# A change to a kernel

A Trainium2 kernel in raw Bass. Each change is traced through the code before it is run; then its result is given, and at the end why.

## The inputs

The reference program's inputs, by name, type and shape:

~~~text
L0_attn_a_x: float32 [16, 512, 128]
L0_attn_a_Wqkv: float32 [128, 384]
L0_attn_a_Wproj: float32 [128, 128]
L0_attn_b_norm_g: float32 [128]
L0_attn_b_norm_b: float32 [128]
L0_attn_b_Wq: float32 [128, 1024]
L0_attn_b_Wkv: float32 [128, 2048]
L0_attn_b_q_scale: float32 [64]
L0_attn_b_k_scale: float32 [64]
L0_attn_b_null_kv: float32 [16, 4, 64]
L0_attn_b_Wout: float32 [1024, 128]
L0_ffn_W_r: float32 [128, 128]
L0_ffn_W_k: float32 [128, 128]
L0_ffn_W_v: float32 [128, 128]
L0_ffn_mu_r: float32 [128]
L0_ffn_mu_k: float32 [128]
~~~

## The kernel

This version passes the check below. Parts that the changes do not touch are left out, as marked.

~~~python
from contextlib import ExitStack
import math
import concourse.bass as bass
from concourse import mybir
F32 = mybir.dt.float32
F16 = mybir.dt.float16
BF16 = mybir.dt.bfloat16
I32 = mybir.dt.int32
ALU = mybir.AluOpType
ACT = mybir.ActivationFunctionType
AX = mybir.AxisListType
P = 128
D = 128
H = 16
DA = D // H
DB = 64
NN = 2
STRIDE = 64
EPS = 1e-5
WS = 64.0
# ... lines 21 to 27 stand in the diff
    NS, S, _ = x.shape
    T = S // P
    NG = S // STRIDE // 2
# ... lines 31 to 37 stand in the diff
            return ctx.enter_context(nc.sbuf_tensor(name, shape, dt))
        def sem(name):
            return ctx.enter_context(nc.semaphore(name))
        def bank(name, dt=F32):
            return ctx.enter_context(nc.psum_tensor(name, [P, 512], dt))
        SA, TA, OA = bank("scores_a"), bank("turned_a"), bank("out_a")
        SC, TR, OB = bank("scores_b"), [bank("turned_b0"), bank("turned_b1")], [bank("out_b0"), bank("out_b1")]
        PROJ_A = [TA, OA]
        PROJ_B = [SC, TR[0], TR[1]]
# ... lines 47 to 60 left out
        ka4 = half(front_space, 0, 2 * S)
        qa4 = half(front_space, 2 * S, 4 * S)
        ht = half(front_space, 4 * S, 5 * S)
        prob_a = front_space[:, 4 * S:5 * S]
        pth_a = half(front_space, 5 * S, 6 * S)
        ptl_a = half(front_space, 6 * S, 7 * S)
        raw = scratch[:].rearrange("p (n s) -> p n s", s=S)
        nh = half(split_space, 0, 2 * S).rearrange("p (a b) s -> p a b s", a=2)
# ... lines 69 to 73 left out
        qst = stack_space[:].rearrange("p (h s) -> p h s", h=H)
        sbias = scratch[:, 0:2 * S].rearrange("p (n s) -> p n s", s=S)
        prob = scratch[:, 2 * S:4 * S].rearrange("p (n s) -> p n s", s=S)
        pth = half(scratch, 4 * S, 11 * S // 2)
        ptl = half(scratch, 11 * S // 2, 7 * S)
        ob = split_space[:, 0:H * DB].rearrange("p (h d) -> p h d", h=H)
# ... lines 80 to 86 stand in the diff
        alibi = sb("alibi", [P, H, S])
        null_i = sb("null_i", [P, T, NN], I32)
        null_f = sb("null_f", [P, T, NN])
        alibi_null = sb("alibi_null", [P, T, NN, H])
# ... lines 91 to 122 left out
        qm = sb("qm", [P, 2, H, P], F16)
# ... lines 124 to 129 left out
        gmin = sb("gmin", [P, H])
        amin = sb("amin", [P, H])
        abias = sb("abias", [P, 2, H])
# ... lines 133 to 139 left out
        kh = sb("kh", [P, H, S], F16)
        kl = sb("kl", [P, H, S], F16)
        vbh = sb("vbh", [P, T, H, DB], F16)
        vbl = sb("vbl", [P, T, H, DB], F16)
        snb = sb("snb", [P, 2, NN, H])
        nmin = sb("nmin", [P, H])
        bmin = sb("bmin", [P, 2, H])
        bden = sb("bden", [P, 2, H])
# ... lines 148 to 185 left out
        a_masked = sem("a_masked")
# ... lines 187 to 191 left out
        a_filled = sem("a_filled")
        a_read = sem("a_read")
        a_bias = sem("a_bias")
        a_exp = sem("a_exp")
        a_turned = sem("a_turned")
        a_pthi = sem("a_pthi")
        a_ptlo = sem("a_ptlo")
        a_pv = sem("a_pv")
# ... lines 200 to 209 left out
        b_proj = sem("b_proj")
        b_raw = sem("b_raw")
        b_sq = sem("b_sq")
# ... lines 213 to 219 left out
        b_nlo = sem("b_nlo")
# ... lines 221 to 223 left out
        b_filled = sem("b_filled")
        b_read = sem("b_read")
        b_biased = sem("b_biased")
        b_exp = sem("b_exp")
# ... lines 228 to 267 left out
        FR = Stream("front", front_space, [SA, TA, OA])
        BK = Stream("back", scratch, [SC, TR[0], TR[1]])
        last_sem = BK.f_done
        xh_a, xl_a = [FR.xn[:].rearrange("p t d -> p (t d)").bitcast(F16)[:, j * S:(j + 1) * S] for j in range(2)]
        xqh, xql = [BK.xn[:].rearrange("p t d -> p (t d)").bitcast(F16)[:, j * S:(j + 1) * S] for j in range(2)]
# ... lines 273 to 279 stand in the diff
                    slots.insert(len(slots) - 1, ("turn_glob", i - 1))
                if i >= 1:
                    units = units[0:3] + [("turn_out", i - 1)] + units[3:4] + [("y", i - 1)] + units[4:]
                slots += units
            return slots + [("turn_glob", T - 1), None, None, ("turn_out", T - 1), ("y", T - 1)]
# ... lines 285 to 291 stand in the diff
                         [("turn_out", (i - 1, 1))] + u[5:6] + [("y", i - 1)] + u[6:])
                slots += u
            return slots + [None, None, ("turn_null", T - 1), None, None, None,
                            ("turn_out", (T - 1, 0)), ("turn_out", (T - 1, 1)), ("y", T - 1)]
        SLOTS_A, SLOTS_B = slots_a(), slots_b()
        def filled(slots, what):
            return sum(s is not None for s in slots[:slots.index(what) + 1])
# ... lines 299 to 310 left out
        def unit(slots, n):
            kind, u = at(slots, n)
            return u if kind == "unit" else None
        A0 = 17
        AM = A0 + 3 * len(SLOTS_A)
        NF = AM + 11
        K0, V0, FK0, Q0 = 6, 14, 18, 24
        GAP = 6
        FQ0 = Q0 + 11
# ... lines 320 to 322 left out
        def weight_front(n):
            if n < 6:
                return 1.0
            if n < A0:
                return 1.2
            if n >= AM:
# ... lines 329 to 335 stand in the diff
                return 1.1
            if n < V0:
                return 1.5
            if n < Q0:
# ... lines 340 to 342 left out
            if n < FQ0:
                return 1.2
            if n < B0:
                return 2.0
            if n >= BM:
# ... lines 348 to 354 stand in the diff
            for n in range(count):
                places.append((so_far + weight(n) / 2) / total)
# ... lines 357 to 367 left out
            def wait(s, n):
                if n > 0:
                    eng.wait_ge(s, n)
            return wait
        def copy(o, i, **kw):
            return nc.scalar.activation(o, i, ACT.Copy, **kw)
        def product(o, ah, al, bh, bl, first=True, last=True):
            nc.tensor.matmul(o, ah, bh, start=first, stop=False, skip_group_check=True)
            nc.tensor.matmul(o, al, bh, start=False, stop=False, skip_group_check=True)
            return nc.tensor.matmul(o, ah, bl, start=False, stop=last, skip_group_check=True)
# ... lines 378 to 380 left out
            def done(self, ins):
                ins.then_inc(self.s, 1)
                self.n += 1
                self.eng.wait_ge(self.s, self.n)
        with nc.Block() as block:
            @block.sync
            def _(sp):
# ... lines 388 to 408 left out
            def _(pool):
                g = nc.gpsimd
                n = [0]
                def done(ins):
                    ins.then_inc(pool_setup, 1)
                    n[0] += 1
                    pool.wait_ge(pool_setup, n[0])
                done(g.memset(ident[:], 0.0))
# ... lines 417 to 429 stand in the diff
                done(g.memset(head_sum[:], 0.0))
                for j in range(2):
                    done(g.memset(head_sum[j * DB:j * DB + DB, H - 2 + j:96 + H - 2:H], 1.0))
                pool.wait_ge(alibi_ready, 1)
                g.affine_select(out=alibi[:, :, S - P:S], in_=alibi[:, :, S - P:S], compare_op=ALU.is_ge, fill=MASKED,
                                base=0, pattern=[[0, H], [-1, P]], channel_multiplier=1).then_inc(pool_ready, 1)
            @block.tensor
            def _(pe):
# ... lines 438 to 443 left out
                pe.transpose(TA[:, 0:NN * H], nkd[:], ident[0:NN * H, 0:NN * H]).then_inc(nulls_turned, 1)
# ... lines 445 to 448 left out
            def _(act):
                n = [0]
                def done(ins):
                    ins.then_inc(act_setup, 1)
                    n[0] += 1
                    act.wait_ge(act_setup, n[0])
# ... lines 455 to 466 left out
            def _(v):
                n = [0]
                def done(ins):
                    ins.then_inc(vec_setup, 1)
                    n[0] += 1
                    v.wait_ge(vec_setup, n[0])
# ... lines 473 to 554 left out
        def streams(order, seq, first=False):
# ... lines 556 to 563 left out
            with nc.Block() as block:
                @block.sync
                def _(sp):
                    wait = waits(sp)
                    def front(n):
                        if n == AM:
                            wait(a_added, T)
                            nxt = x[1] if first else x[(seq + 2) % NS]
                            sp.dma_start(x_in[:], nxt.rearrange("(t p) d -> p t d", p=P)).then_inc(x_loaded, 16)
# ... lines 573 to 579 stand in the diff
                                wait(b_nlo, m)
                                for j in range(2):
                                    for (src, tile, half) in (((nh, qst, 0), (nl, qst, 1)) if kind else
                                                              ((nh, kh, 0), (nh, kh, 1), (nl, kl, 0), (nl, kl, 1))):
                                        sp.dma_start(
                                            tile[half * DB:half * DB + DB, 4 * pair + j:4 * pair + j + 3:2, :],
                                            src[j * DB:j * DB + DB, pair % 2, :, :]).then_inc(b_spread[pair % 2], 16)
# ... lines 587 to 595 left out
                def _(pool):
                    wait = waits(pool)
# ... lines 598 to 613 stand in the diff
                                nc.gpsimd.tensor_tensor(nl[:, (a // 2) % 2, a % 2, :], raw[:, a % 8, :],
                                                        nh[:, (a // 2) % 2, a % 2, :], ALU.subtract).then_inc(b_nlo, 1)
                    run(front, back)
                @block.tensor
                def _(pe):
# ... lines 619 to 624 left out
                    def mix(st, k, n):
# ... lines 626 to 636 left out
                        if n == 9:
                            wait(st.f_ka, 1)
                            for t in range(T):
                                ins = pe.matmul(b0[:, t * P:(t + 1) * P], st.ka[:, t * P:(t + 1) * P], wft[:, 2, :],
# ... lines 641 to 656 stand in the diff
                        ng = 2 * (i - 1)
                        v = SA[:, 0:ng * H].rearrange("p (g h) -> p g h", h=H)
                        wait(a_masked, GR * (i + 1))
                        for h in range(H):
                            ins = pe.matmul(v[:, :, h], qm[:, i % 2, h, :], ka4[:, h // GR, 0:ng * STRIDE:STRIDE],
# ... lines 662 to 689 stand in the diff
                                    vgl[v, :, :].rearrange("p h d -> p (h d)"), first=False).then_inc(a_out, 1)
                    def front(n):
                        if n == 3:
                            turn_x(FR, 1, FR.xn, SA)
# ... lines 694 to 755 left out
                    def b_qk(a):
# ... lines 757 to 760 left out
                        product(PROJ_B[j % 3][:], wbh[:, kind, b * P:(b + 1) * P], wbl[:, kind, b * P:(b + 1) * P],
                                xs[0][:], xs[1][:]).then_inc(b_proj, 1)
# ... lines 763 to 774 left out
                    def b_nullsc(i):
                        for h in range(H):
                            o = SC[:, h:h + H + 1:H]
                            q = qst[:, h, i * P:(i + 1) * P]
                            pe.matmul(o, q, nkh[:, h:h + H + 1:H], start=True, stop=False, skip_group_check=True)
# ... lines 780 to 812 stand in the diff
                                product(OB[k][:], pnh[:], pnl[:], nvbh[:, hs, :].rearrange("p h d -> p (h d)"),
                                        nvbl[:, hs, :].rearrange("p h d -> p (h d)"), first=False).then_inc(b_out, 1)
# ... lines 815 to 880 left out
                def _(act):
# ... lines 882 to 904 left out
                    def front(n):
                        if n == 1:
                            root(FR, 1)
                        if n == 4:
                            wait(FR.turned, 1)
                            copy(xh_a[:], SA[:]).then_inc(xh_ready, 1)
                        if 6 <= n < 14:
# ... lines 912 to 914 left out
                            copy(ht[:, a % 2, :], PROJ_A[a % 2][:]).then_inc(a_hi, 1)
                        if n == 15:
                            wait(va_proj, 1)
                            copy(vah[:, :, :, 0:DA].rearrange("p t h d -> p (t h) d"),
                                 SA[:].rearrange("p (t d) -> p t d", d=DA)).then_inc(va_hi, 1)
                        if A0 <= n < AM:
                            slot, sub = (n - A0) // 3, (n - A0) % 3
                            kind, arg = at(SLOTS_A, slot)
# ... lines 923 to 932 stand in the diff
                                    wait(a_filled, filled(SLOTS_A, (kind, arg)))
                                    wait(a_out, arg - 2)
                                    copy(pgh[0:ng * H, :], SA[0:ng * H, 0:P]).then_inc(a_ghi, 1)
                                if kind == "turn_out":
# ... lines 937 to 954 stand in the diff
                        if n >= AM:
                            mix(FR, 2, n - AM)
                    def b_root(kind):
                        wait(b_clamped, kind + 1)
                        order.done(act.activation(rn[:], rn[:], ACT.Ln, scale=256.0))
                        act.activation(rn[:], rn[:], ACT.Exp, scale=-0.5, bias=epsb[0:96, 1:2]).then_inc(b_rn, 1)
                    def b_his(a):
                        wait(b_norm, a + 1)
# ... lines 963 to 975 stand in the diff
                        copy(vbh[:, t, 8 * hf:8 * hf + 8, :].rearrange("p h d -> p (h d)"),
                             PROJ_B[(a + 8) % 3][:]).then_inc(vb_hi, 1)
                    def back(n):
                        if n == 1:
                            root(BK, 1)
                        if n == 4:
                            root(BK, 2)
                            wait(BK.turned, 1)
                            copy(xh_b[:], TR[0][:]).then_inc(b_xh, 1)
                        if n == 7:
                            wait(BK.turned, 2)
# ... lines 987 to 1001 stand in the diff
                            b_his(8 + 2 * (n - FQ0 - 1))
                            b_his(8 + 2 * (n - FQ0 - 1) + 1)
                        if B0 <= n < BM:
                            slot = n - B0
# ... lines 1006 to 1012 stand in the diff
                            if kind == "turn_null":
                                wait(b_filled, filled(SLOTS_B, (kind, arg)))
                                wait(b_out, 2 * arg)
                                copy(pnh[:], SC[0:NN * H, 0:P]).then_inc(b_nhi2, 1)
                            if kind == "turn_out":
                                i, j = arg
                                wait(b_filled, filled(SLOTS_B, (kind, arg)))
# ... lines 1020 to 1033 stand in the diff
                        if n >= BM:
                            mix(BK, 3, n - BM)
                    run(front, back)
                @block.vector
                def _(v):
# ... lines 1039 to 1055 left out
                    def mix(st, k, n, src, dst, free):
# ... lines 1057 to 1062 left out
                        if n == 5:
                            wait(st.f_xt, 1)
                            wait(st.ln_ready, k + 1)
                            for j in (1, 0):
                                done(v.tensor_scalar(st.prev[:], st.xt[:, 0:S], colx[:, 1 + j:2 + j], None, ALU.mult))
                                v.scalar_tensor_tensor(out=st.mixed[:, j, :], in0=st.xt[:, 1:1 + S], scalar=cols[:, 4 + j:5 + j],
                                                       in1=st.prev[:], op0=ALU.mult, op1=ALU.add).then_inc(st.f_mixed, 1)
                                wait(st.f_mixed, 2 - j)
                        if n == 7:
                            wait(st.f_e, 1)
                            v.tensor_scalar(st.ez[:], st.ez[:], 1e18, 1.0, ALU.min, ALU.add).then_inc(st.f_e1, 1)
                            wait(st.f_relu, 1)
                            v.scalar_tensor_tensor(out=st.ka[:], in0=b1[:], scalar=0.0, in1=st.kr[:],
                                                   op0=ALU.max, op1=ALU.mult).then_inc(st.f_ka, 1)
                        if n == 10:
                            wait(st.f_gate, 1)
                            wait(st.f_v, 1)
                            done(v.tensor_tensor(st.gv[:], b0[:], st.gate[:], ALU.mult))
                            free()
# ... lines 1082 to 1101 stand in the diff
                    def a_gmin(i):
                        ng = 2 * (i - 1)
                        wait(a_gt, i - 2)
                        wait(a_filled, filled(SLOTS_A, ("glob", i)))
                        v.tensor_scalar(sgs[:, 0:ng * H], SA[:, 0:ng * H], C_A, None, ALU.mult).then_inc(a_read, 1)
                        wait(a_read, misc(SLOTS_A, ("glob", i)))
                        done(v.tensor_reduce(gmin[:], sgs[:, 0:ng * H].rearrange("p (g h) -> p h g", h=H), AX.X, ALU.min))
                    def a_norm(i):
# ... lines 1110 to 1116 stand in the diff
                        done(v.reciprocal(rden_a[:], o[:, :, DA]))
                        v.tensor_tensor(oa[:].rearrange("p (h d) -> p h d", d=DA), o[:, :, 0:DA],
                                        rden_a[:].unsqueeze(2).broadcast_to([P, H, DA]), ALU.mult).then_inc(a_normed, 1)
                    def front(n):
# ... lines 1121 to 1126 left out
                        if n == 5:
                            wait(xh_ready, 1)
                            v.tensor_tensor(xl_a[:], SA[:], xh_a[:], ALU.subtract).then_inc(xl_ready, 1)
# ... lines 1130 to 1134 left out
                        if 7 <= n < 15:
# ... lines 1136 to 1139 left out
                            v.scalar_tensor_tensor(out=dst[:, grp, :], in0=ht[:, a % 2, :], scalar=lo_rows[:, kind:kind + 1],
                                                   in1=PROJ_A[a % 2][:], op0=ALU.mult, op1=ALU.add).then_inc(a_stacked, 1)
                        if n == 16:
                            wait(va_hi, 1)
                            v.tensor_tensor(val[:, :, :, 0:DA].rearrange("p t h d -> p (t h) d"),
                                            SA[:].rearrange("p (t d) -> p t d", d=DA),
                                            vah[:, :, :, 0:DA].rearrange("p t h d -> p (t h) d"), ALU.subtract).then_inc(va_ready, 1)
                            wait(vg_proj, 1)
                            one = blk[0:NG * H, :].unsqueeze(2).broadcast_to([NG * H, H, DA])
                            done(v.scalar_tensor_tensor(out=vgt[:], in0=OA[0:NG * H, 0:D].rearrange("p (h d) -> p h d", d=DA),
                                                        scalar=1.0 / WS, in1=one, op0=ALU.mult, op1=ALU.mult))
                            done(v.tensor_copy(vgh[:, :, 0:DA], vgt[:]))
                            v.tensor_tensor(vgl[:, :, 0:DA], vgt[:], vgh[:, :, 0:DA], ALU.subtract).then_inc(vg_ready, 1)
                        if A0 <= n < AM:
                            slot, sub = (n - A0) // 3, (n - A0) % 3
# ... lines 1155 to 1167 stand in the diff
                                    a_min(arg)
                                if kind == "glob":
                                    a_gmin(arg)
                                if kind == "y":
                                    wait(a_filled, filled(SLOTS_A, (kind, arg)))
                                    v.tensor_tensor(x_a[:, arg, :], SA[:, 0:D], x_in[:, arg, :], ALU.add).then_inc(a_added, 1)
# ... lines 1174 to 1179 left out
                        if n == AM:
                            wait(a_added, T)
                        if n >= AM:
                            mix(FR, 2, n - AM, x_a, x_f, (lambda: wait(b_added, T)) if has_back else (lambda: None))
                    def b_rsplit(kind):
                        wait(b_rn, kind + 1)
                        if kind:
                            wait(b_fan, 8)
# ... lines 1188 to 1193 stand in the diff
                        scale = cols[:, 3:4] if a < 8 else colx[:, 0:1]
                        v.scalar_tensor_tensor(out=raw[:, a % 8, :], in0=OB[a % 2][:], scalar=scale,
                                               in1=raw[:, a % 8, :], op0=ALU.mult, op1=ALU.mult).then_inc(b_norm, 1)
                    def b_vlo(a):
                        t, hf = a // 2, a % 2
                        wait(vb_hi, a + 1)
                        v.tensor_tensor(vbl[:, t, 8 * hf:8 * hf + 8, :].rearrange("p h d -> p (h d)"), PROJ_B[(a + 8) % 3][:],
                                        vbh[:, t, 8 * hf:8 * hf + 8, :].rearrange("p h d -> p (h d)"),
                                        ALU.subtract).then_inc(vb_lo, 1)
                    def b_nullbias(i):
                        wait(b_filled, filled(SLOTS_B, ("null", i)))
                        v.tensor_tensor(snb[:, i % 2].rearrange("p n h -> p (n h)"), SC[:, 0:NN * H],
                                        alibi_null[:, i].rearrange("p n h -> p (n h)"), ALU.add).then_inc(b_read, 1)
# ... lines 1207 to 1222 stand in the diff
                        done(v.tensor_tensor(den[:], bden[:, i % 2, :], pn[:, 0:H], ALU.add))
                        done(v.tensor_tensor(den[:], den[:], pn[:, H:2 * H], ALU.add))
                        done(v.reciprocal(rden_b[:], den[:]))
                        for k in range(2):
                            wait(b_out, 2 * i + k + 1)
                            hs = slice(k * OBH, (k + 1) * OBH)
                            v.tensor_tensor(ob[:, hs, :], OB[k][:].rearrange("p (h d) -> p h d", d=DB),
                                            rden_b[:, hs].unsqueeze(2).broadcast_to([P, OBH, DB]), ALU.mult).then_inc(b_normed, 1)
                    def back(n):
# ... lines 1232 to 1238 left out
                        if n == 5:
                            ln_apply(BK, 2, BK.xn, xn2)
                            wait(b_xh, 1)
                            v.tensor_tensor(xl_b[:], TR[0][:], xh_b[:], ALU.subtract).then_inc(b_xl, 1)
# ... lines 1243 to 1248 stand in the diff
                                wait(xq_lo, 1)
                                wait(b_rns, kind)
                                v.tensor_scalar(rn[:], OB[0][0:96, :], 4.096e-21, None, ALU.max).then_inc(b_clamped, 1)
# ... lines 1252 to 1255 left out
                        if FK0 < n <= FK0 + 8:
                            b_norms(n - FK0 - 1)
                        if FQ0 <= n < FQ0 + 4:
                            b_norms(8 + 2 * (n - FQ0))
                            b_norms(8 + 2 * (n - FQ0) + 1)
                        if B0 <= n < BM:
# ... lines 1262 to 1274 stand in the diff
                                                    snb[:, i % 2], ALU.subtract).then_inc(b_nt, 1)
                            if kind == "null":
                                b_nullbias(arg)
                            if kind == "y":
                                wait(b_filled, filled(SLOTS_B, (kind, arg)))
# ... lines 1280 to 1286 stand in the diff
                            if kind == "turn_null":
                                wait(b_nhi2, arg + 1)
                                v.tensor_tensor(pnl[:], SC[0:NN * H, 0:P], pnh[:], ALU.subtract).then_inc(b_read, 1)
                        if n == BM:
                            wait(b_added, T)
# ... lines 1292 to 1295 left out
        streams(FRONT_ONLY, None, first=True)
# ... lines 1297 to 1319 left out
~~~

## The check

Each version is built for the chip and then run in the instruction-level simulator with its race detector on. The run must end, and the outputs must be finite and agree with the reference within bounds. A version can fail by a data race, a semaphore race, a deadlock, NaN or inf, wrong values, a read of memory that it has not written, or a refusal by the build. The simulator fills memory that was never written with NaN and refuses most reads of bytes that still belong to an earlier tile.

## Change 1, to the kernel above

~~~diff
--- before.py
+++ after.py
@@ -21,7 +21,6 @@
 MASKED = 1e30
 REPS = 4
 GR = 4
-UA = H // 2
 OBH = 8
 def program(nc, x, a_wqkv, a_wproj, b_g, b_b, b_wq, b_wkv, b_qs, b_ks, b_nullkv, b_wout,
             f_wr, f_wk, f_wv, f_mur, f_muk, out):
@@ -31,7 +30,10 @@
     C_A = 1.0 / (WS * WS * math.sqrt(DA))
     start = 2.0 ** (-2.0 ** (-(math.log2(H) - 3)))
     slopes = [start * start ** h for h in range(H)]
-    NUA, NUB = T * UA, T * H
+    UNITS_A = [(i, h, n) for i in range(T) for n in (512 // (min(i + 1, 2) * P),) for h in range(0, H, n)]
+    UNITS_B = [(i, h, n) for i in range(T) for n in (max(512 // ((i + 1) * P), 1),) for h in range(0, H, n)]
+    def upto(units, i):
+        return sum(t <= i for t, _, _ in units)
     ctx = ExitStack()
     with ctx:
         def sb(name, shape, dt=F32):
@@ -80,7 +82,7 @@
         obt = split_space[:, H * DB:2 * H * DB].rearrange("p (c q) -> p c q", q=P)
         ident = sb("ident", [P, P])
         identb = sb("identb", [P, P], BF16)
-        mask_a = sb("mask_a", [P, 2, 2 * P], BF16)
+        mask_a = sb("mask_a", [P, 2 * P], BF16)
         lo_rows = sb("lo_rows", [P, 3])
         rowi = sb("rowi", [P, 4], I32)
         head_rows = sb("head_rows", [P, GR])
@@ -273,7 +275,7 @@
         def slots_a():
             slots = []
             for i in range(T):
-                units = [("unit", UA * i + k) for k in range(UA)]
+                units = [("unit", k) for k in range(upto(UNITS_A, i - 1), upto(UNITS_A, i))]
                 if i >= 2:
                     slots.append(("glob", i))
                 if i >= 3:
@@ -285,7 +287,7 @@
         def slots_b():
             slots = []
             for i in range(T):
-                u = [("unit", H * i + k) for k in range(H)]
+                u = [("unit", k) for k in range(upto(UNITS_B, i - 1), upto(UNITS_B, i))]
                 slots.append(("null", i))
                 if i >= 1:
                     u = (u[0:1] + [("turn_null", i - 1)] + u[1:4] + [("turn_out", (i - 1, 0))] + u[4:5] +
@@ -329,7 +331,7 @@
                 return 1.4
             kind, arg = at(SLOTS_A, (n - A0) // 3)
             if kind == "unit":
-                return 0.7 if arg < UA else 1.0
+                return 1.0
             return 0.3
         def weight_back(n):
             if n < K0:
@@ -348,7 +350,7 @@
                 return 1.5
             kind, arg = at(SLOTS_B, n - B0)
             if kind == "unit":
-                return (0.85, 0.95, 1.2, 1.45)[arg // H]
+                return (1.9, 1.6, 1.2, 1.45)[UNITS_B[arg][0]]
             return {"null": 1.5, "turn_null": 0.8, "turn_out": 1.2, "y": 2.5}.get(kind, 1.2)
         def placed(count, weight):
             total, so_far, places = sum(weight(n) for n in range(count)), 0, []
@@ -417,13 +419,12 @@
                 g.affine_select(out=ident[:], in_=ident[:], compare_op=ALU.not_equal, fill=1.0,
                                 base=0, pattern=[[-1, P]], channel_multiplier=1).then_inc(ident_ready, 1)
                 done(g.memset(mask_a[:], 0.0))
-                for hh in range(2):
-                    done(g.affine_select(out=mask_a[:, hh, 0:P], in_=mask_a[:, hh, 0:P], compare_op=ALU.is_gt,
-                                         fill=MASKED, base=0, pattern=[[1, P]], channel_multiplier=-1))
-                    done(g.affine_select(out=mask_a[:, hh, P:2 * P], in_=mask_a[:, hh, P:2 * P], compare_op=ALU.is_ge,
-                                         fill=MASKED, base=0, pattern=[[-1, P]], channel_multiplier=1))
-                    for k in range(0, P, STRIDE):
-                        done(g.memset(mask_a[:, hh, k:k + 1], 0.0))
+                done(g.affine_select(out=mask_a[:, 0:P], in_=mask_a[:, 0:P], compare_op=ALU.is_gt,
+                                     fill=MASKED, base=0, pattern=[[1, P]], channel_multiplier=-1))
+                done(g.affine_select(out=mask_a[:, P:2 * P], in_=mask_a[:, P:2 * P], compare_op=ALU.is_ge,
+                                     fill=MASKED, base=0, pattern=[[-1, P]], channel_multiplier=1))
+                for k in range(0, P, STRIDE):
+                    done(g.memset(mask_a[:, k:k + 1], 0.0))
                 done(g.iota(dist_i[:], pattern=[[-1, S]], base=S - P, channel_multiplier=1))
                 done(g.iota(null_i[:], pattern=[[P, T], [-1, NN]], base=NN, channel_multiplier=1))
                 g.iota(rowi[:], pattern=[[0, 4]], base=0, channel_multiplier=1).then_inc(iotas_ready, 1)
@@ -573,7 +574,7 @@
                     def back(n):
                         for kind in range(2):
                             for pair in range(4):
-                                if n != (FK0 + 4 + 2 * pair, FQ0 + 2 + pair)[kind]:
+                                if n != (FK0 + 3 + 2 * pair + 2 * (pair >= 2), FQ0 + 2 + pair)[kind]:
                                     continue
                                 m = kind * 8 + 2 * pair + 2
                                 wait(b_nhi, m)
@@ -598,16 +599,17 @@
                     def front(n):
                         for i in range(T):
                             for r in range(GR):
-                                if n != (15 if i == 0 else A0 + 3 * SLOTS_A.index(("unit", UA * (i - 1) + 1 + r)) + 1):
+                                if n != (15 if i == 0 else A0 + 3 * SLOTS_A.index(("unit", upto(UNITS_A, i - 2))) + 2 * r):
                                     continue
                                 wait(a_stacked, 8)
                                 if i >= 2:
-                                    wait(a_filled, filled(SLOTS_A, ("unit", UA * (i - 1) - 1)))
-                                nc.gpsimd.tensor_scalar(qm[:, i % 2, r:H:GR, :], qa4[:, :, i * P:(i + 1) * P],
-                                                        head_rows[:, r:r + 1], None, ALU.mult).then_inc(a_masked, 1)
+                                    wait(a_filled, filled(SLOTS_A, ("unit", upto(UNITS_A, i - 2) - 1)))
+                                nc.gpsimd.tensor_tensor(qm[:, i % 2, r:H:GR, :], qa4[:, :, i * P:(i + 1) * P],
+                                                        head_rows[:, r:r + 1].unsqueeze(2).broadcast_to([P, GR, P]),
+                                                        ALU.mult).then_inc(a_masked, 1)
                     def back(n):
                         for a in range(16):
-                            if n == (FK0 + 2 + a if a < 8 else FQ0 + 1 + (a - 8) // 2):
+                            if n == (FK0 + 2 + a + 2 * (a >= 4) if a < 8 else FQ0 + 1 + (a - 8) // 2):
                                 wait(b_nhi, a + 1)
                                 if a >= 4:
                                     wait(*spread(a // 2 - 2))
@@ -641,16 +643,15 @@
                                                 start=True, stop=True)
                             ins.then_inc(st.f_v, 1)
                     def a_sc(u):
-                        i, hp = u // UA, u % UA
-                        nk = min(i + 1, 2)
-                        if hp == 0:
+                        i, h0, nh = UNITS_A[u]
+                        w = min(i + 1, 2) * P
+                        if h0 == 0:
                             wait(a_masked, GR * (i + 1))
-                        pe.matmul(SA[:, 0:2 * nk * P], identb[:], mask_a[:, :, (2 - nk) * P:2 * P],
+                        pe.matmul(SA[:, 0:nh * w], identb[:], mask_a[:, 2 * P - w:2 * P].unsqueeze(1).broadcast_to([P, nh, w]),
                                   start=True, stop=False, skip_group_check=True)
-                        for hh in range(2):
-                            h = 2 * hp + hh
-                            ins = pe.matmul(SA[:, hh * nk * P:(hh + 1) * nk * P], qm[:, i % 2, h, :],
-                                            ka4[:, h // GR, (i + 1 - nk) * P:(i + 1) * P], start=False, stop=True,
+                        for j in range(nh):
+                            ins = pe.matmul(SA[:, j * w:(j + 1) * w], qm[:, i % 2, h0 + j, :],
+                                            ka4[:, (h0 + j) // GR, (i + 1) * P - w:(i + 1) * P], start=False, stop=True,
                                             skip_group_check=True)
                         return ins
                     def a_glob(i):
@@ -662,28 +663,27 @@
                                             start=True, stop=True)
                         return ins
                     def a_turn(u):
-                        nk = min(u // UA + 1, 2)
                         wait(a_exp, u + 1)
                         wait(a_ptlo, u)
-                        for c in range(2 * nk):
+                        for c in range(UNITS_A[u][2] * min(UNITS_A[u][0] + 1, 2)):
                             ins = pe.transpose(TA[:, c * P:(c + 1) * P], prob_a[:, c * P:(c + 1) * P], ident[:])
                         ins.then_inc(a_turned, 1)
                     def a_pvs(u):
-                        i, hp = u // UA, u % UA
+                        i, h0, nh = UNITS_A[u]
                         nk = min(i + 1, 2)
                         wait(a_ptlo, u + 1)
-                        if hp == 0:
+                        if h0 == 0:
                             wait(a_normed, i)
-                        for hh in range(2):
-                            h = 2 * hp + hh
+                        for j in range(nh):
+                            h = h0 + j
                             o = OA[:, h * (DA + 1):(h + 1) * (DA + 1)]
                             for c in range(nk):
                                 kt = i + 1 - nk + c
-                                s = slice((hh * nk + c) * P, (hh * nk + c + 1) * P)
+                                s = slice((j * nk + c) * P, (j * nk + c + 1) * P)
                                 ins = product(o, pth_a[:, u % 2, s], ptl_a[:, u % 2, s], vah[:, kt, h, :], val[:, kt, h, :],
-                                              first=(hp == 0 and hh == 0 and c == 0))
+                                              first=(h == 0 and c == 0))
                         ins.then_inc(a_pv, 1)
-                        if hp == UA - 1 and i >= 2:
+                        if h0 + nh == H and i >= 2:
                             wait(a_read, misc(SLOTS_A, ("turn_glob", i)))
                             v = slice(0, 2 * (i - 1) * H)
                             product(OA[:, 0:H * (DA + 1)], pgh[v, :], pgl[v, :], vgh[v, :, :].rearrange("p h d -> p (h d)"),
@@ -780,33 +780,39 @@
                             ins = pe.matmul(o, q, nkl[:, h:h + H + 1:H], start=False, stop=True, skip_group_check=True)
                         return ins
                     def b_sc(u):
-                        i, h = u // H, u % H
+                        i, h0, nh = UNITS_B[u]
                         w = (i + 1) * P
-                        q = qst[:, h, i * P:(i + 1) * P]
-                        pe.matmul(SC[:, 0:w], q, kh[:, h, 0:w], start=True, stop=False)
-                        return pe.matmul(SC[:, 0:w], q, kl[:, h, 0:w], start=False, stop=True)
+                        for j in range(nh):
+                            q = qst[:, h0 + j, i * P:(i + 1) * P]
+                            o = SC[:, j * w:(j + 1) * w]
+                            pe.matmul(o, q, kh[:, h0 + j, 0:w], start=True, stop=False, skip_group_check=True)
+                            ins = pe.matmul(o, q, kl[:, h0 + j, 0:w], start=False, stop=True, skip_group_check=True)
+                        return ins
                     def b_turn(u):
+                        i, h0, nh = UNITS_B[u]
                         wait(b_exp, u + 1)
                         wait(b_ptlo, u - 1)
-                        for c in range(u // H + 1):
+                        for c in range(nh * (i + 1)):
                             ins = pe.transpose(TR[u % 2][:, c * P:(c + 1) * P], prob[:, u % 2, c * P:(c + 1) * P], ident[:])
                         ins.then_inc(b_turned, 1)
                     def b_pvs(u):
-                        i, h = u // H, u % H
-                        k = h // OBH
+                        i, h0, nh = UNITS_B[u]
+                        k = h0 // OBH
                         wait(b_ptlo, u + 1)
-                        if h % OBH == 0:
+                        if h0 % OBH == 0:
                             if i >= 1:
                                 wait(b_normed, 2 * (i - 1) + k + 1)
                             else:
                                 wait(b_norm, 16)
-                        o = OB[k][:, (h % OBH) * DB:(h % OBH + 1) * DB]
-                        for c in range(i + 1):
-                            s = slice(c * P, (c + 1) * P)
-                            ins = product(o, pth[:, u % 3, s], ptl[:, u % 3, s], vbh[:, c, h, :], vbl[:, c, h, :],
-                                          first=(h % OBH == 0 and c == 0))
+                        for j in range(nh):
+                            h = h0 + j
+                            o = OB[k][:, (h % OBH) * DB:(h % OBH + 1) * DB]
+                            for c in range(i + 1):
+                                s = slice((j * (i + 1) + c) * P, (j * (i + 1) + c + 1) * P)
+                                ins = product(o, pth[:, u % 3, s], ptl[:, u % 3, s], vbh[:, c, h, :], vbl[:, c, h, :],
+                                              first=(h % OBH == 0 and c == 0))
                         ins.then_inc(b_pv, 1)
-                        if h == H - 1:
+                        if h0 + nh == H:
                             wait(b_read, misc(SLOTS_B, ("turn_null", i)))
                             for k in range(2):
                                 hs = slice(k * OBH, (k + 1) * OBH)
@@ -923,10 +929,9 @@
                             if sub == 0:
                                 u = unit(SLOTS_A, slot - 2)
                                 if u is not None:
-                                    w = 2 * min(u // UA + 1, 2) * P
                                     wait(a_turned, u + 1)
                                     wait(a_pv, u - 1)
-                                    copy(pth_a[:, u % 2, 0:w], TA[:, 0:w]).then_inc(a_pthi, 1)
+                                    copy(pth_a[:, u % 2, :], TA[:]).then_inc(a_pthi, 1)
                             if sub == 1:
                                 if kind == "turn_glob":
                                     ng = 2 * (arg - 1)
@@ -937,18 +942,16 @@
                                     wait(a_filled, filled(SLOTS_A, (kind, arg)))
                                     copy(oat[:], SA[:, 0:P]).then_inc(a_read, 1)
                             if sub == 2 and kind == "unit":
-                                i = arg // UA
-                                hp = arg % UA
-                                nk = min(i + 1, 2)
+                                i, h0, nh = UNITS_A[arg]
+                                w = min(i + 1, 2) * P
                                 wait(a_bias, arg + 1)
                                 wait(a_turned, arg)
-                                for hh in range(2):
-                                    h = 2 * hp + hh
-                                    s = slice(hh * nk * P, (hh + 1) * nk * P)
+                                for j in range(nh):
+                                    s = slice(j * w, (j + 1) * w)
                                     ins = act.activation(prob_a[:, s], SA[:, s], ACT.Exp, scale=-C_A,
-                                                         bias=abias[:, i % 2, h:h + 1])
+                                                         bias=abias[:, i % 2, h0 + j:h0 + j + 1])
                                 ins.then_inc(a_exp, 1)
-                                if hp == UA - 1 and i >= 2:
+                                if h0 + nh == H and i >= 2:
                                     ng = 2 * (i - 1)
                                     wait(a_gt, i - 1)
                                     act.activation(pg[:, 0:ng * H], gt[:, 0:ng * H], ACT.Exp).then_inc(a_gexp, 1)
@@ -963,13 +966,11 @@
                         if a >= 4:
                             wait(*spread(a // 2 - 2))
                         copy(nh[:, (a // 2) % 2, a % 2, :], raw[:, a % 8, :]).then_inc(b_nhi, 1)
-                    def b_evac(a):
+                    def b_square(a):
                         j = a if a < 8 else a + 8
                         wait(b_proj, a + 1)
                         wait(b_ss, a - 1)
                         act.activation(sq[:, a % 2, :], PROJ_B[j % 3][:], ACT.Square).then_inc(b_sq, 1)
-                        wait(b_nlo, a - 7)
-                        copy(raw[:, a % 8, :], PROJ_B[j % 3][:]).then_inc(b_raw, 1)
                     def b_vhi(a):
                         t, hf = a // 2, a % 2
                         wait(vb_proj, a + 1)
@@ -987,15 +988,15 @@
                             order.done(act.activation(xq[:], TR[1][:], ACT.Identity, scale=cols[:, 0:1], bias=cols[:, 1:2]))
                             copy(xqh[:], xq[:]).then_inc(xq_hi, 1)
                         if K0 <= n < K0 + 8:
-                            b_evac(n - K0)
+                            b_square(n - K0)
                         if n == V0 + 2:
                             b_root(0)
                         if V0 <= n < V0 + 8:
                             b_vhi(n - V0)
-                        if FK0 + 1 < n <= FK0 + 9:
-                            b_his(n - FK0 - 2)
+                        if FK0 + 1 < n <= FK0 + 11 and n not in (FK0 + 6, FK0 + 7):
+                            b_his(n - FK0 - (2 if n < FK0 + 6 else 4))
                         if Q0 <= n < Q0 + 8:
-                            b_evac(8 + n - Q0)
+                            b_square(8 + n - Q0)
                         if n == Q0 + 9:
                             b_root(1)
                         if FQ0 < n <= FQ0 + 4:
@@ -1006,7 +1007,7 @@
                             kind, arg = at(SLOTS_B, slot)
                             u = unit(SLOTS_B, slot - 3)
                             if u is not None:
-                                w = (u // H + 1) * P
+                                w = UNITS_B[u][2] * (UNITS_B[u][0] + 1) * P
                                 wait(b_turned, u + 1)
                                 wait(b_pv, u - 2)
                                 copy(pth[:, u % 3, 0:w], TR[u % 2][:, 0:w]).then_inc(b_pthi, 1)
@@ -1020,14 +1021,16 @@
                                 copy(obt[:, 4 * j:4 * j + 4, :].rearrange("p c q -> p (c q)"), SC[:]).then_inc(b_read, 1)
                             u = unit(SLOTS_B, slot - 1)
                             if u is not None:
-                                i, h = u // H, u % H
+                                i, h0, nh = UNITS_B[u]
                                 w = (i + 1) * P
                                 wait(b_biased, u + 1)
                                 wait(b_turned, u - 1)
-                                act.activation(prob[:, u % 2, 0:w], sbias[:, u % 2, 0:w], ACT.Exp, scale=-1.0,
-                                               bias=bmin[:, i % 2, h:h + 1],
-                                               accum_out=bden[:, i % 2, h:h + 1]).then_inc(b_exp, 1)
-                                if h == H - 1:
+                                for j in range(nh):
+                                    s, h = slice(j * w, (j + 1) * w), slice(h0 + j, h0 + j + 1)
+                                    ins = act.activation(prob[:, u % 2, s], sbias[:, u % 2, s], ACT.Exp, scale=-1.0,
+                                                         bias=bmin[:, i % 2, h], accum_out=bden[:, i % 2, h])
+                                ins.then_inc(b_exp, 1)
+                                if h0 + nh == H:
                                     wait(b_nt, i + 1)
                                     wait(b_normed, 2 * i)
                                     act.activation(pn[:], nt[:], ACT.Exp).then_inc(b_nexp, 1)
@@ -1082,20 +1085,19 @@
                             dv, sv = dst[:].rearrange("p t d -> p (t d)"), src[:].rearrange("p t d -> p (t d)")
                             v.tensor_tensor(dv, st.gv[:], sv, ALU.add).then_inc(st.f_done, 1)
                     def a_min(u):
-                        i, hp = u // UA, u % UA
-                        nk = min(i + 1, 2)
+                        i, h0, nh = UNITS_A[u]
+                        hs = slice(h0, h0 + nh)
                         wait(a_filled, filled(SLOTS_A, ("unit", u)))
-                        m, b = amin[:, 2 * hp:2 * hp + 2], abias[:, i % 2, 2 * hp:2 * hp + 2]
-                        done(v.tensor_reduce(m, SA[:, 0:2 * nk * P].rearrange("p (h k) -> p h k", h=2), AX.X, ALU.min))
+                        done(v.tensor_reduce(amin[:, hs], SA[:].rearrange("p (h k) -> p h k", h=nh), AX.X, ALU.min))
                         if i >= 2:
-                            ins = v.scalar_tensor_tensor(out=b, in0=m, scalar=C_A, in1=gmin[:, 2 * hp:2 * hp + 2],
+                            ins = v.scalar_tensor_tensor(out=abias[:, i % 2, hs], in0=amin[:, hs], scalar=C_A, in1=gmin[:, hs],
                                                          op0=ALU.mult, op1=ALU.min)
                         else:
-                            ins = v.tensor_scalar(b, m, C_A, None, ALU.mult)
+                            ins = v.tensor_scalar(abias[:, i % 2, hs], amin[:, hs], C_A, None, ALU.mult)
                         ins.then_inc(a_bias, 1)
-                        if hp == UA - 1 and i >= 2:
+                        if h0 + nh == H and i >= 2:
                             ng = 2 * (i - 1)
-                            wait(a_bias, UA * (i + 1))
+                            wait(a_bias, u + 1)
                             v.tensor_tensor(gt[:, 0:ng * H].rearrange("p (g h) -> p g h", h=H),
                                             abias[:, i % 2, :].unsqueeze(1).broadcast_to([P, ng, H]),
                                             sgs[:, 0:ng * H].rearrange("p (g h) -> p g h", h=H), ALU.subtract).then_inc(a_gt, 1)
@@ -1110,7 +1112,7 @@
                         if i >= 2:
                             wait(a_out, i - 1)
                         else:
-                            wait(a_pv, UA * (i + 1))
+                            wait(a_pv, upto(UNITS_A, i))
                         if i >= 1:
                             wait(a_filled, filled(SLOTS_A, ("turn_out", i - 1)))
                         o = OA[:, 0:H * (DA + 1)].rearrange("p (h d) -> p h d", d=DA + 1)
@@ -1155,13 +1157,12 @@
                             kind, arg = at(SLOTS_A, slot)
                             if sub == 0:
                                 u = unit(SLOTS_A, slot - 3)
-                                if u is not None and u % UA == UA - 1:
-                                    a_norm(u // UA)
+                                if u is not None and sum(UNITS_A[u][1:]) == H:
+                                    a_norm(UNITS_A[u][0])
                                 u = unit(SLOTS_A, slot - 2)
                                 if u is not None:
-                                    w = 2 * min(u // UA + 1, 2) * P
                                     wait(a_pthi, u + 1)
-                                    v.tensor_tensor(ptl_a[:, u % 2, 0:w], TA[:, 0:w], pth_a[:, u % 2, 0:w], ALU.subtract
+                                    v.tensor_tensor(ptl_a[:, u % 2, :], TA[:], pth_a[:, u % 2, :], ALU.subtract
                                                     ).then_inc(a_ptlo, 1)
                             if sub == 1:
                                 if kind == "unit":
@@ -1188,6 +1189,11 @@
                         done(v.tensor_copy(rnh[:], rn[:]))
                         v.scalar_tensor_tensor(out=rns[:], in0=rnh[:], scalar=lo_rows[0:96, 2:3], in1=rn[:],
                                                op0=ALU.mult, op1=ALU.add).then_inc(b_rns, 1)
+                    def b_save(a):
+                        j = a if a < 8 else a + 8
+                        wait(b_proj, a + 1)
+                        wait(b_nlo, a - 7)
+                        v.tensor_copy(raw[:, a % 8, :], PROJ_B[j % 3][:]).then_inc(b_raw, 1)
                     def b_norms(a):
                         wait(b_fan, a + 1)
                         wait(b_raw, a + 1)
@@ -1207,16 +1213,17 @@
                         wait(b_read, misc(SLOTS_B, ("null", i)))
                         done(v.tensor_tensor(nmin[:], snb[:, i % 2, 0, :], snb[:, i % 2, 1, :], ALU.min))
                     def b_bias(u):
-                        i, h = u // H, u % H
+                        i, h0, nh = UNITS_B[u]
                         w = (i + 1) * P
-                        n = filled(SLOTS_B, ("unit", u))
-                        wait(b_filled, n)
+                        wait(b_filled, filled(SLOTS_B, ("unit", u)))
                         wait(b_exp, u - 1)
-                        v.tensor_tensor_reduce(sbias[:, u % 2, 0:w], SC[:, 0:w], alibi[:, h, S - w:S],
-                                               1.0, nmin[:, h:h + 1], ALU.add, ALU.min,
-                                               bmin[:, i % 2, h:h + 1]).then_inc(b_biased, 1)
+                        for j in range(nh):
+                            s, h = slice(j * w, (j + 1) * w), slice(h0 + j, h0 + j + 1)
+                            ins = v.tensor_tensor_reduce(sbias[:, u % 2, s], SC[:, s], alibi[:, h0 + j, S - w:S],
+                                                         1.0, nmin[:, h], ALU.add, ALU.min, bmin[:, i % 2, h])
+                        ins.then_inc(b_biased, 1)
                     def b_normal(i):
-                        wait(b_exp, H * (i + 1))
+                        wait(b_exp, upto(UNITS_B, i))
                         wait(b_nexp, i + 1)
                         if i >= 1:
                             wait(b_filled, filled(SLOTS_B, ("turn_out", (i - 1, 1))))
@@ -1243,6 +1250,10 @@
                         if n == 8:
                             wait(xq_hi, 1)
                             v.tensor_tensor(xql[:], xq[:], xqh[:], ALU.subtract).then_inc(xq_lo, 1)
+                        if K0 <= n < K0 + 8:
+                            b_save(n - K0)
+                        if Q0 <= n < Q0 + 8:
+                            b_save(8 + n - Q0)
                         for kind, at_step in ((0, V0 + 1), (1, Q0 + 8)):
                             if n == at_step:
                                 wait(b_ss, 8 * kind + 8)
@@ -1262,13 +1273,13 @@
                             slot = n - B0
                             kind, arg = at(SLOTS_B, slot)
                             u = unit(SLOTS_B, slot - 5)
-                            if u is not None and u % H == H - 1:
-                                b_normal(u // H)
+                            if u is not None and sum(UNITS_B[u][1:]) == H:
+                                b_normal(UNITS_B[u][0])
                             if kind == "unit":
                                 b_bias(arg)
-                                i, h = arg // H, arg % H
-                                if h == H - 1:
-                                    wait(b_biased, H * (i + 1))
+                                i, h0, nh = UNITS_B[arg]
+                                if h0 + nh == H:
+                                    wait(b_biased, arg + 1)
                                     wait(b_nexp, i)
                                     v.tensor_tensor(nt[:].rearrange("p (n h) -> p n h", h=H),
                                                     bmin[:, i % 2, :].unsqueeze(1).broadcast_to([P, NN, H]),
@@ -1280,7 +1291,7 @@
                                 v.tensor_tensor(x_b[:, arg, :], SC[:, 0:D], x_f[:, arg, :], ALU.add).then_inc(b_added, 1)
                             u = unit(SLOTS_B, slot - 3)
                             if u is not None:
-                                w = (u // H + 1) * P
+                                w = UNITS_B[u][2] * (UNITS_B[u][0] + 1) * P
                                 wait(b_pthi, u + 1)
                                 v.tensor_tensor(ptl[:, u % 3, 0:w], TR[u % 2][:, 0:w], pth[:, u % 3, 0:w], ALU.subtract
                                                 ).then_inc(b_ptlo, 1)
~~~

### Trace

1. The hunks, in order.
- `UA` goes; `UNITS_A`, `UNITS_B`, `upto` group heads per unit.
- `mask_a` shrinks to `[P, 2P]`; its setup loses the `hh` loop.
- Slot lists and weights use the new units.
- SP spread steps for kind 0 move; pool `qm` masking moves and becomes `tensor_tensor`; pool `b_nlo` steps move.
- PE `a_sc`, `a_turn`, `a_pvs`, `b_sc`, `b_turn`, `b_pvs` loop over `nh` heads (SA, TA, OA, SC, TR, OB).
- ACT: full-width `pth_a` copy, Exp per head, `b_evac` becomes `b_square` without the `raw` copy, `b_his` steps move.
- DVE: `a_min`, `a_norm`, `b_bias`, `b_normal` recounted; new `b_save` copies `PROJ_B` to `raw`.

2. Unit counts. `xh_a[:]` is copied from the 512-column `SA[:]` and has width S, so S = 512, T = 4. `UNITS_A`: 4 units of 4 heads for i=0, then 8 of 2 heads; `upto` gives 4, 12, 20, 28, and `upto(-1)` = 0. `nh*w` is always 512, so the full-width `TA[:]` and `SA[:]` reads cover written columns. `UNITS_B`: n = 4, 2, 1, 1; counts 4, 8, 16, 16; widths 512, 512, 384, 512, all within one bank. Groups of 4 or 2 never straddle `OBH` = 8.

3. The moved PSUM read. Before, ScalarE did both reads of `PROJ_B[j % 3]`, the Square and the copy to `raw`, on one engine. Now:
- ACT `b_square(a)`: `wait(b_proj, a + 1)`, `wait(b_ss, a - 1)`, then `act.activation(sq[...], PROJ_B[j % 3][:], ACT.Square).then_inc(b_sq, 1)`.
- DVE `b_save(a)`: `wait(b_proj, a + 1)`, `wait(b_nlo, a - 7)`, then `v.tensor_copy(raw[:, a % 8, :], PROJ_B[j % 3][:]).then_inc(b_raw, 1)`.

Both run at step n = K0 + a, and again at Q0 + a − 8.

4. Is either read ordered after the other? Trip a=0, j=0, bank `SC`: ACT waits `b_proj >= 1`; `wait(b_ss, -1)` emits nothing because of `if n > 0`. DVE waits `b_proj >= 1`; `wait(b_nlo, -7)` emits nothing. The same increment from the `product` in `b_qk` releases both engines. Trip a=1, bank `TR[0]`: both wait `b_proj >= 2` only. Middle trip a=8, j=16, bank `TR[0]`: DVE adds `b_nlo >= 1`, which concerns the low split of a=0, not the Square of a=8. Last trip a=15, j=23, bank `TR[1]`: `b_nlo >= 8`, again earlier work. `b_save` has no wait on `b_sq`, and `b_square` has none on `b_raw`. The DVE neighbours before `b_save(0)` (`b_xh` at n=5) tie it to ACT work at n=4 only. The two engines therefore read all 128 partitions of one bank with no order between them.

5. Does a read against a read count? The Trainium skill, "PSUM — Partial Sum Buffer", states that any two engines on one bank and quadrant at once collide, ScalarE read with VectorE read included, giving an error status and wrong data for the readers. The kernel's other two-engine PSUM reads are chained: the `ptl_a` subtract of `TA` waits `a_pthi`, `b_vlo` waits `vb_hi`, the `xl_b` subtract waits `b_xh`. `b_save` is the one printed pair with no such chain. This is a bank conflict at n = 6 of the first back stream, missing its order on every schedule.

6. Waits lost with the removed copy. The old `b_raw` came from an ACT copy queued behind the Square, so a PE wait on `b_raw` also covered the Square before the bank was rewritten at a+3. Now `b_raw` says nothing about the Square. The waits of `b_qk` are in lines left out, so this second exposure is not decided. Likewise the writer of `raw` is now DVE, and `scratch` earlier users are guarded in lines not printed; `b_norms` still has `wait(b_raw, a + 1)` before reading `raw`.

7. Could `b_save` deadlock on `b_nlo`? With FK0 = 18, Q0 = 24: `b_his(a)` for a=0..3 sits at n=20..23, a=4..7 at n=26..29. Pool `b_nlo` steps are `FK0 + 2 + a + 2*(a>=4)`: 20..23, 26..29, matching. `b_save(8+k)` at n=24+k needs `b_nlo >= k+1`, produced at n ≤ 23 for k ≤ 3 and at n=26..29 for k=4..7 (needed at 28..31). `b_his(a)` needs `b_norm >= a+1` from DVE n=19+a, which comes before. Spreads sit at n=21, 23, 27, 29 and need `b_nhi` = 2, 4, 6, 8, made at n=21, 23, 27, 29. `b_his(4)` at 26 needs spread 0 from 21. No cycle forms.

8. Pool masking. For i=1 the steps are A0 + 3·index(unit 0) + 2r = 17, 19, 21, 23, writing `qm[:, 1]`, whose first reader waits `a_masked >= 8`. For i=2, the write to `qm[:, 0]` waits `a_filled` through unit 3, the last of i=0. For i=3, it waits through unit 11; ("glob", 1) does not exist, so no other reader of `qm[:, 1]` remains. `a_glob(i)` comes after the step of unit `upto(i-2)`+6 sub-steps, so the increments precede the PE wait. Shapes are `[P, 4, P]` on all three operands, all in SBUF.

9. PSUM flags. `a_sc` writes all 512 columns with `start=True`, then accumulates per head; correct. In `b_sc`, head j's `start=True` clears the bits of the whole bank, but head j−1 has finished its two matmuls and a clear leaves data intact; matmuls complete in order. `a_pvs` and `b_pvs` use `first` only for the first head in the bank, and later heads use other columns whose bits are clear, so they overwrite and then add. The broadcast `mask_a` operand has dims [P, nh, w] with step 0, 512 moving columns; the Trainium skill does not say whether the build accepts a zero step there.

10. Short slot list for i=0. In B: null 0, units 0..3 at slots 1..4, null 1 at 5, unit 4 at 6, turn_null 0 at 7. The null Exp runs on ACT at slot 5 (unit at slot−1), `pth` of unit 3 at slot 7, `b_normal(0)` at slot 9, turn_out (0,0) at slot 11. These offsets from the last unit are those of the old layout, since the inserts are relative to tile boundaries. In A the same holds: `a_norm(0)` at slot 6, turn_out 0 at slot 7. Recounted waits: `a_pv >= upto` = 4, 12; `b_exp >= upto` = 4, 12, 28, 44; `u + 1` equals these at each last unit. One increment per unit on the last instruction of a strict-FIFO queue keeps the counts.

11. Weighing. The counts, slot offsets and accumulation flags hold. A build refusal of the zero-step moving operand would come first but has no printed support. The certain fault is steps 4 and 5: ScalarE's Square and VectorE's `tensor_copy` read `PROJ_B[0]` released by the same `b_proj` value with nothing between them. The forecast is a data race of the PSUM bank kind, first at `b_save(0)` against `b_square(0)`; a pass would need the detector to ignore two readers and `b_qk` to cover the Square.

Verdict before the run: it fails with a data race (chance of passing: 25 in 100).

### Result

The version failed with a data race.

~~~text
PsumBankConflict: PSUM bank conflict (core 0): Activation READ(scores_b) and the earlier DVE READ(scores_b) both use PSUM bank 3, partitions 0-31, and nothing orders them: the earlier instruction is DVE instruction #292 and engine Activation is only synchronized with DVE instructions through #291.
Prior Instruction I-4962 : DVE TensorCopy wait:S[b_proj]>=1 out=[dt.float32@scratch_set:[[4096, 128], [1, 512]]] in=[dt.float32@scores_b_set:[[512, 128], [1, 512]]]  update:S[b_raw]++1
Current Instruction I-4205 : ACT Activation wait:S[b_proj]>=1 out=[dt.float32@bias_space_set:[[1024, 128], [1, 512]]] in=[dt.float32@scores_b_set:[[512, 128], [1, 512]], 0, 1, 0] func=ActivationFunctionType.Square  update:S[b_sq]++1
~~~

## Trying a fix

Steps 4 to 6 found this. The message's DVE TensorCopy (I-4962) is `b_save(0)` and its Activation Square (I-4205) is `b_square(0)`: both wait only `b_proj`>=1 and read `scores_b`, bank 3. `b_save(a)` must wait `b_sq >= a + 1`, which also lets `b_raw` again cover the Square.

~~~diff
--- before.py
+++ after.py
@@ -1194,4 +1194,5 @@
                         wait(b_proj, a + 1)
                         wait(b_nlo, a - 7)
+                        wait(b_sq, a + 1)
                         v.tensor_copy(raw[:, a % 8, :], PROJ_B[j % 3][:]).then_inc(b_raw, 1)
                     def b_norms(a):
~~~

`b_sq` rises once per Square, in order of `a`, so the wait separates the two reads for all sixteen trips and both uses of each bank. The Square waits only `b_proj` and `b_ss`, neither of which likely needs `b_raw` of the same `a`, so no cycle is expected. DVE also inherits what ScalarE had observed before it writes `scratch`. The left-out PE waits, and the regrouped units that the first fault hid, remain the risk; passing is more likely than not. Chance of passing: 76 in 100.

The patched version passed the check.

The run confirms that the added wait orders the reported pair, and no later fault appeared (not run on a chip). It cures the fault: the Square and the copy of one `a` no longer overlap, yet the copy stays on VectorE. `wait(b_proj, a + 1)` is now redundant there. The forecast's "both uses of each bank" miscounts: the sixteen trips use each of three banks five or six times. Its point that neither `b_proj` nor `b_ss` needs `b_raw` of the same `a`, marked likely, rests on left-out PE lines.

## Why change 1 failed

The deciding rule comes from the Trainium skill, "PSUM — Partial Sum Buffer": two engines must not access one bank and quadrant at once, reads against reads included. Before the change the Square and the copy were both on ScalarE, so one engine made both reads.

A chip could be harmed too, where the two reads overlap: that page reports an error status and wrong data for colliding ScalarE and VectorE reads.

The trace in hindsight. The forecast was right, and steps 4 and 5 decided it. Step 6 left the waits of `b_qk` undecided, and they are still not printed; with the repair a wait on `b_raw` covers the Square again, and the passing run reported no race there. Step 9's doubt about the zero-step `mask_a` operand is settled for the build, which accepted it; on a chip it is not run. The patched version keeps the schedules of steps 7, 8 and 10, so the simulator found no deadlock or wrong count there. Step 7 rested on the left-out interleaving in `run`, and step 10 on left-out PE slot offsets and on likeness to the old layout.

To carry over. When a PSUM read moves to another engine, list every read or write that a different engine makes in the same bank and quadrant, and check that a wait, or a chain of waits, orders it against the moved read. Two engines that only wait on the same producer semaphore are not ordered against each other.
